# A change to a kernel

A Trainium2 kernel in Tile. Each change is traced through the code before it is run; then its result is given, and at the end why.

## The inputs

From the reference program:

~~~python
kernel_name = 'mk_conv_attn_hybrid_d2_conv_nchw256_2a61af'
~~~

The reference program's inputs, by name, type and shape:

~~~text
x: float32 [8, 256, 32, 32]
L0_conv_norm1_w: float32 [256]
L0_conv_norm1_b: float32 [256]
L0_conv_norm2_w: float32 [256]
L0_conv_norm2_b: float32 [256]
L0_conv_gamma1: float32 [256, 1, 1]
L0_conv_gamma2: float32 [256, 1, 1]
L0_conv_qkv_w: float32 [512, 256]
L0_conv_qkv_g: float32 [512]
L0_conv_qkv_b: float32 [512]
L0_conv_qkv_m: float32 [512]
L0_conv_qkv_v: float32 [512]
L0_conv_pe_w: float32 [256, 1, 3, 3]
L0_conv_pe_g: float32 [256]
L0_conv_pe_b: float32 [256]
L0_conv_pe_m: float32 [256]
L0_conv_pe_v: float32 [256]
L0_conv_proj_w: float32 [256, 256]
L0_conv_proj_g: float32 [256]
L0_conv_proj_b: float32 [256]
L0_conv_proj_m: float32 [256]
L0_conv_proj_v: float32 [256]
L0_conv_pi_w: float32 [1024, 256]
L0_conv_dw_w: float32 [1024, 1, 3, 3]
L0_conv_fft_p: float32 [256, 1, 1, 8, 5]
L0_conv_po_w: float32 [256, 512]
L1_attn_WQ: float32 [256, 256]
L1_attn_WK: float32 [256, 256]
L1_attn_WV: float32 [256, 256]
L1_ffn_Wr: float32 [256, 8]
L1_ffn_br: float32 [8]
L1_ffn_W1: float32 [8, 256, 256]
L1_ffn_b1: float32 [8, 256]
L1_ffn_g1: float32 [8, 256]
L1_ffn_be1: float32 [8, 256]
L1_ffn_m1: float32 [8, 256]
L1_ffn_v1: float32 [8, 256]
L1_ffn_W2: float32 [8, 256, 256]
L1_ffn_b2: float32 [8, 256]
L1_ffn_g2: float32 [8, 256]
L1_ffn_be2: float32 [8, 256]
L1_ffn_m2: float32 [8, 256]
L1_ffn_v2: float32 [8, 256]
L1_ffn_Wo: float32 [8, 256, 256]
L1_ffn_bo: float32 [8, 256]
~~~

## The kernel

This version passes the check below. Parts that the changes do not touch are left out, as marked.

~~~python
import math
from contextlib import ExitStack, suppress
import concourse.bass as bass
import concourse.tile as tile
from concourse import mybir
from concourse.masks import make_identity
from concourse._compat import with_exitstack
F32 = mybir.dt.float32
F32R = mybir.dt.float32r
BF16 = mybir.dt.bfloat16
AF = mybir.ActivationFunctionType
ALU = mybir.AluOpType
AX = mybir.AxisListType
PSUM = bass.MemoryType.PSUM
DRAM = bass.MemoryType.DRAM
P = 128
B, C, H, W = 8, 256, 32, 32
N = H * W
HALF = 512
KC = C // P
NH, KD, HD = 4, 32, 64
HID = 2 * C
NE = 8
PS = 8
NT = N // P
QC = 256
# ... lines 27 to 97 left out
):
# ... lines 99 to 101 left out
    const = ctx.enter_context(tc.tile_pool(name="const", bufs=1))
    dram = ctx.enter_context(tc.tile_pool(name="dram", bufs=1, space=DRAM))
    small = ctx.enter_context(tc.tile_pool(name="small", bufs=4))
# ... lines 105 to 121 left out
    def bn_fold(g, b, m, v, eps, name, extra=None):
# ... lines 123 to 125 left out
        nc.scalar.activation(s, cols(v), AF.Sqrt, bias=eps)
# ... lines 127 to 136 left out
    def transpose_rows(p, width, pT, q0, ps_t):
        nj = width // P
        for j0 in range(0, nj, 4):
            jn = min(4, nj - j0)
            tp = ps_t.tile([P, 4, P], F32, tag="tp", name="tp")
            for j in range(jn):
                nc.tensor.transpose(tp[:, j, :], p[:, (j0 + j) * P : (j0 + j + 1) * P], ident)
            nc.scalar.copy(pT[:, j0 : j0 + jn, q0 : q0 + P], tp[:, :jn, :])
    at_d = dram.tile([P, KC, C], F32, name="at_d")
    t_d = [dram.tile([P, KC, N], F32, tag=f"td{b}", name=f"td{b}") for b in range(B)]
    def layer0_shifted():
        with ExitStack() as l0:
            wpool = l0.enter_context(tc.tile_pool(name="w0g", bufs=1))
            one = l0.enter_context(tc.tile_pool(name="one0g", bufs=1))
            two = l0.enter_context(tc.tile_pool(name="two0g", bufs=2))
            ps_s = l0.enter_context(tc.tile_pool(name="ps_s0g", bufs=2, space=PSUM))
            ps_t = l0.enter_context(tc.tile_pool(name="ps_t0g", bufs=2, space=PSUM))
            ps_m = l0.enter_context(tc.tile_pool(name="ps_m0g", bufs=2, space=PSUM))
# ... lines 155 to 176 left out
            with tc.tile_pool(name="fsetg", bufs=1) as fset:
# ... lines 178 to 201 left out
            def dwconv(dst, p, wname, g):
                d3 = dst.rearrange("p (h w) -> p h w", w=W)
                for k in range(9):
                    src = p[:, k // 3 : k // 3 + H, k % 3 : k % 3 + W]
                    wk = col(wname, 9 * g + k)
                    if k == 0:
                        nc.vector.tensor_scalar_mul(d3, src, wk)
                    else:
                        nc.vector.scalar_tensor_tensor(d3, src, wk, d3, ALU.mult, ALU.add)
            def rms_norm(b, wname, bname):
                xn = one.tile([P, KC, N], F32, tag="xn", name="xn")
                for h in range(2):
                    hs = slice(h * HALF, (h + 1) * HALF)
# ... lines 215 to 221 left out
                    nc.scalar.activation(r, ms, AF.Sqrt, bias=eps_rms)
                    nc.vector.reciprocal(r, r)
                    for k in range(KC):
                        nc.vector.tensor_mul(xn[:, k, hs], t[b][:, k, hs], r)
                        nc.scalar.activation(
                            xn[:, k, hs], xn[:, k, hs], AF.Identity, bias=col(bname, k), scale=col(wname, k)
                        )
                return xn
            def conv1x1(ps, w, o0, src, hs):
                for k in range(KC):
                    nc.tensor.matmul(
                        ps, w[:, k, o0 : o0 + P], src[:, k, hs], start=(k == 0), stop=(k == KC - 1)
                    )
            def attention(b):
# ... lines 236 to 238 left out
                for g in range(4):
                    for h in range(2):
                        hs = slice(h * HALF, (h + 1) * HALF)
                        pq = ps_m.tile([P, HALF], F32, tag="mm", name="pq")
                        conv1x1(pq, qkvw, g * P, xn, hs)
                        dst = qk[:, g, hs] if g < 2 else o[:, g - 2, hs]
                        nc.scalar.activation(
                            dst, pq, AF.Identity, bias=qkv_o[:, g : g + 1], scale=qkv_s[:, g : g + 1]
                        )
                        if g >= 2:
                            nc.gpsimd.tensor_copy(interior(vpad[g - 2], h), dst.rearrange("p (h w) -> p h w", w=W))
                vT = one.tile([P, NT, C], F32, tag="vT", name="vT")
                for g in range(KC):
                    for j0 in range(0, NT, 4):
                        tp = ps_t.tile([P, 4, P], F32, tag="tp", name="tpv")
                        for j in range(4):
                            nc.tensor.transpose(tp[:, j, :], o[:, g, (j0 + j) * P : (j0 + j + 1) * P], ident)
                        nc.vector.tensor_copy(vT[:, j0 : j0 + 4, g * P : (g + 1) * P], tp)
                for g in range(KC):
                    dwconv(o[:, g, :], vpad[g], "pe_w", g)
                    nc.scalar.activation(
                        o[:, g, :], o[:, g, :], AF.Identity, bias=pe_o[:, g : g + 1], scale=pe_s[:, g : g + 1]
                    )
                yield
                for hd in range(NH):
                    kp = slice(hd * KD, (hd + 1) * KD)
                    vp = slice((hd % 2) * HD, (hd % 2 + 1) * HD)
                    for qc in range(N // QC):
                        pT = two.tile([P, NT, QC], F32, tag="pT", name="pT")
                        for qt in range(QC // P):
                            q0 = qc * QC + qt * P
                            s = ps_s.tile([P, N], F32, tag="s", name="s")
                            for h in range(2):
                                hs = slice(h * HALF, (h + 1) * HALF)
# ... lines 273 to 279 left out
                            nc.scalar.activation(pr, s, AF.Exp, bias=nm, accum_out=sm)
# ... lines 281 to 296 left out
                for g in range(KC):
                    for h in range(2):
                        hs = slice(h * HALF, (h + 1) * HALF)
# ... lines 300 to 302 left out
                        nc.scalar.activation(
                            a, pp, AF.Identity, bias=proj_o[:, g : g + 1], scale=proj_s[:, g : g + 1]
                        )
                        nc.gpsimd.tensor_add(t[b][:, g, hs], t[b][:, g, hs], a)
            def ffn(b):
# ... lines 308 to 311 left out
                for g in range(ng):
                    halves = []
                    for side in range(2):
                        og = side * ng + g
                        pad = hpad[side]
                        for h in range(2):
                            hs = slice(h * HALF, (h + 1) * HALF)
                            ph = ps_m.tile([P, HALF], F32, tag="mm", name="ph")
                            conv1x1(ph, piw, og * P, xn, hs)
                            nc.scalar.copy(interior(pad, h), ph.rearrange("p (h w) -> p h w", w=W))
                        dst = two.tile([P, N], F32, tag="conv", name="conv", bufs=3)
                        dwconv(dst, pad, "dw_w", og)
                        halves.append(dst.rearrange("p (n r k c) -> p k n r c", r=PS, k=2, c=W // 2))
# ... lines 325 to 330 left out
                    hid.append(act)
                for n in range(H // PS):
# ... lines 333 to 339 left out
                    nc.scalar.copy(z, pz)
# ... lines 341 to 380 left out
    keep = ctx.enter_context(tc.tile_pool(name="keep", bufs=1))
    pe, act, dve, pool = (InOrder(tc, e) for e in (nc.tensor, nc.scalar, nc.vector, nc.gpsimd))
    t = [None] * B
    with ExitStack() as l0:
        wpool = l0.enter_context(tc.tile_pool(name="w0", bufs=1))
        one = l0.enter_context(tc.tile_pool(name="one0", bufs=1))
        two = l0.enter_context(tc.tile_pool(name="two0", bufs=2))
        ps_s = l0.enter_context(tc.tile_pool(name="ps_s0", bufs=2, space=PSUM))
        ps_o = l0.enter_context(tc.tile_pool(name="ps_o0", bufs=1, space=PSUM))
        ps_m = l0.enter_context(tc.tile_pool(name="ps_m0", bufs=2, space=PSUM))
# ... lines 391 to 468 left out
        def rows(ap):
            return ap.rearrange("p (h w) -> p h w", w=W)
        def tap(dst, p, w, k):
            src = p[:, k // 3 : k // 3 + H, k % 3 : k % 3 + W]
            dve.scalar_tensor_tensor(rows(dst), src, w[:, k : k + 1], rows(dst), ALU.mult, ALU.add)
        OTHERS = (0, 1, 2, 3, 5, 6, 7, 8)
        def rms_norm(b, wname, xn, first=False):
# ... lines 476 to 485 left out
            def sums(h):
# ... lines 487 to 551 left out
        def queries_keys(b):
            att[b] = {"xn": one.tile([P, KC, N], F32, tag="xn", name="xn")}
            yield from rms_norm(b, "n1w", att[b]["xn"], b == 0)
            for g, h in ((0, 0), (1, 0), (1, 1), (0, 1)) if b == 0 else ((0, 0), (0, 1), (1, 0), (1, 1)):
# ... lines 556 to 563 left out
                bias = qkv_o[:, g : g + 1]
                act.activation(hi[:, hs], pq, AF.Identity, bias=bias)
                dve.scalar_tensor_tensor(lo[:, hs], pq, bias, hi[:, hs].bitcast(F32), ALU.add, ALU.subtract)
                if b == 0 and (g, h) == (1, 0):
                    st = att[b]["kst"] = one.tile([P, NH, N], F32R, tag="kst", name="kst")
                    for r in range(4):
                        eng, src = ((dve, hi.bitcast(F32)), (pool, lo))[r // 2]
# ... lines 571 to 577 left out
        def stack(b, parts=((0, slice(0, N)), (1, slice(0, N)))):
            for g, part in parts:
# ... lines 580 to 584 left out
                for r in range(4):
                    src = (hi, lo, hi, lo)[r] if g == 0 else (hi, hi, lo, lo)[r]
# ... lines 587 to 591 left out
        def values(b):
# ... lines 593 to 598 left out
            def take(g):
                assert b == 0 or b - 1 in conved
                bias = qkv_o[:, 2 + g : 3 + g]
# ... lines 602 to 605 left out
            def turn(g, h):
                tp = ps_m.tile([P, 4, P], F32, tag="mm", name="tpv")
# ... lines 608 to 637 left out
        def attend(b, at_once):
            qst, kst, vT = (att[b][n] for n in ("qst", "kst", "vT"))
            nj = NT
            todo, late, sums_of = [], [], {}
# ... lines 642 to 680 left out
            def products():
                c, j, pT = late.pop(0)
                if c not in sums_of:
                    sums_of[c] = (
                        ps_o.tile([P, NH // 2, QC], F32, tag="po", name="po"),
                        ps_o.tile([P, QC], F32, tag="sm", name="sums"),
                    )
                product(*sums_of[c], j, pT)
                return c if j == nj - 1 else None
            def closed(c):
                todo.extend(close(c, *sums_of.pop(c)))
            units = [(c, j) for c in range(N // QC) for j in range(nj)]
            since = 0
            while units:
# ... lines 695 to 697 left out
                for c, j in now:
# ... lines 699 to 703 left out
                    ss.append(s)
                for (c, j), s in zip(now, ss):
# ... lines 706 to 710 left out
                    late.append((c, j, pT))
# ... lines 712 to 725 left out
            att[b]["rest"] = close(done, *sums_of.pop(done))
# ... lines 727 to 731 left out
        def project(b, halves):
            for h in halves:
                hs = slice(h * HALF, (h + 1) * HALF)
                assert b in conved and spreads[b] * QC >= (h + 1) * HALF
                if h == 0:
                    both = ps_s.tile([P, KC, HALF], F32, tag="s", name="pp")
                    pps = [both[:, g, :] for g in range(KC)]
# ... lines 739 to 747 left out
        def norm2(b):
            xn2[b] = one.tile([P, KC, N], F32, tag="xn2", name="xn2")
            for n, us in enumerate(rms_norm(b, "n2w", xn2[b])):
                ready2[b] = n == 6
                yield us
        def group_tile(n):
            if n < ng:
                return two.tile([P, N], F32, tag="hid", name="x1", bufs=ng + 1)
            return two.tile([P, N], F32, tag="conv", name="conv", bufs=3)
        def open_group(b, n, pad):
            assert ready2[b]
            dst = group_tile(n)
            yield pad, dst
            for h in range(2):
                hs = slice(h * HALF, (h + 1) * HALF)
                ph = ps_m.tile([P, HALF], F32, tag="mm", name="ph")
                conv1x1(ph, piw, n * P, xn2[b], hs)
                act.activation(interior(pad, h), rows(ph), AF.Identity, bias=pi_o[:, n : n + 1])
                act.activation(dst[:, hs], ph, AF.Identity, bias=dw_o[:, n : n + 1], scale=dw_w[:, n, 4:5])
                yield
        def group_on_pe(b, n):
# ... lines 769 to 771 left out
            for h in range(2):
                hs = slice(h * HALF, (h + 1) * HALF)
                ph = ps_m.tile([P, HALF], F32, tag="mm", name="ph")
                conv1x1(ph, piw, n * P, xn2[b], hs)
                act.activation(interior(pad, h), rows(ph), AF.Identity, bias=pi_o[:, n : n + 1])
            for k in range(9):
                act.activation(diag[:, k, :], ident, AF.Copy, scale=dw_w[:, n, k : k + 1])
            yield
            dst = group_tile(n)
            r = H // 2
            for h in range(2):
# ... lines 783 to 788 left out
                act.copy(dst[:, h * HALF : (h + 1) * HALF], pc)
                if h == 1:
                    hid_of[b]["h"][n] = dst
                    complete(b)
                yield
        def hidden(b, lead, on_pe=(), alone=False):
            opening = cur = None
            on_dve = [n for n in range(2 * ng) if n not in on_pe]
            for i, us in enumerate(lead):
# ... lines 798 to 809 left out
            for m, n in enumerate(on_dve):
                pad, dst = cur
                for i, k in enumerate(OTHERS):
# ... lines 813 to 821 left out
                    tap(dst, pad, dw_w[:, n, :], k)
                    yield 1.3
                hid["h"][n] = dst
                complete(b)
        def groups_on_pe(b, groups):
            for n in groups:
                yield from group_on_pe(b, n)
        def complete(b):
# ... lines 830 to 833 left out
            gate(b)
        def gate(b):
            hid = hid_of[b]
            while len(hid["out"]) < hid["gelu"] and ng + len(hid["out"]) in hid["h"]:
                g = len(hid["out"])
                prod = two.tile([P, N], F32, tag="hid", name="hid", bufs=ng + 1)
                blocks = prod.rearrange("p (n k r c) -> p k n r c", r=PS, k=2, c=W // 2)
                a, b2 = (hid["h"][j].rearrange("p (n r k c) -> p k n r c", r=PS, k=2, c=W // 2) for j in (g, ng + g))
                for k in range(2):
                    dve.tensor_mul(blocks[:, k], a[:, k], b2[:, k])
                hid["out"].append(prod)
                if hid["alone"]:
                    mix(b, g)
        def gelu_steps(b):
            hid = hid_of[b]
            while hid["gelu"] < ng:
                h1 = hid["h"][hid["gelu"]]
                act.activation(h1, h1, AF.Gelu)
                hid["gelu"] += 1
                gate(b)
# ... lines 854 to 865 left out
        def spectrum(b):
            hid = hid_of[b]["out"]
            nb = H // PS
            def first(n):
                assert len(hid) == ng
                if b in mixed:
                    pz = mixed[b][n // 2][:, n % 2]
                    z = two.tile([P, 2, C], F32, tag="ev", name="zf", bufs=3)
                    act.copy(z, pz)
# ... lines 875 to 881 left out
                act.copy(z, pz)
                return z
            def second(z):
# ... lines 885 to 887 left out
                dve.tensor_mul(gf, pf, filt.unsqueeze(1).to_broadcast([P, 2, C]))
# ... lines 889 to 900 left out
            for n in range(nb + 2):
                if n < nb:
                    z[n] = first(n)
# ... lines 904 to 913 left out
        def weave(main, side, every, rest=True):
            for n, us in enumerate(main):
# ... lines 916 to 920 left out
            if rest:
                yield from side
        def none():
            yield from ()
        def later_on(n, steps):
            for _ in range(n):
                yield 0.0
            yield from steps
# ... lines 929 to 1001 left out
        for i, src in enumerate((wqT, wkT)):
            nc.sync.dma_start(lin[:, i], src.rearrange("(k p) o -> p k o", p=P))
        def scores_matrix():
            for i in range(2):
                tp = ps_m.tile([P, KC, KC, P], F32, tag="mm", name="tpw")
                for g in range(KC):
                    for k in range(KC):
                        pe.transpose(tp[:, g, k, :], lin[:, i, k, g * P : (g + 1) * P], ident)
                act.copy(lin[:, 2 + i], tp.rearrange("p g k d -> p g (k d)"))
                yield 0.5
            pa = ps_m.tile([P, KC, C], F32, tag="mm", name="pa")
            for g in range(KC):
                for k in range(KC):
                    pe.matmul(
                        pa[:, g, :], lin[:, 3, k, g * P : (g + 1) * P], lin[:, 2, k, :], start=(k == 0), stop=(k == KC - 1)
                    )
            act.activation(lin[:, 0], pa, AF.Copy, scale=1.0 / math.sqrt(C))
# ... lines 1019 to 1037 left out
        bad = keep.tile([1, 1], mybir.dt.int32, name="bad")
# ... lines 1039 to 1043 left out
    wm = ctx.enter_context(tc.tile_pool(name="wm", bufs=1))
    wrs = wm.tile([P, KC, NE], F32, name="wrs")
    nc.sync.dma_start(wrs, wr.rearrange("(k p) e -> p k e", p=P))
    brs = wm.tile([1, NE], F32, name="brs")
    nc.sync.dma_start(brs, br)
    wT = wm.tile([4 * NE, N], F32R, name="wT")
    w_of = []
    for e in range(NE):
        w_of.append([])
        for name in ("w1", "w2", "wo"):
            w_ = wm.tile([P, KC, C], F32, tag=f"{name}_{e}", name=f"{name}_{e}")
            w_of[e].append(w_)
    nc.vector.tensor_scalar_mul(wrs, wrs, 1.0 / B)
    sel_ = wm.tile([4 * NE, NE, P], F32, tag="tz0", name="sel_")
    nc.gpsimd.memset(sel_, 0.0)
    for half in range(2):
        nc.gpsimd.affine_select(
            out=sel_, in_=sel_, compare_op=ALU.not_equal, fill=1.0, base=-NE * half,
            pattern=[[-1, NE], [0, P]], channel_multiplier=1,
        )
# ... lines 1064 to 1077 stand in the diff
                a11, a21, a12, a22 = (w_[:, k, g * P : (g + 1) * P] for k in range(KC) for g in range(KC))
                dve.tensor_add(s_[:, 0, :], a21, a22)
                yield
                dve.tensor_sub(s_[:, 1, :], s_[:, 0, :], a11)
                yield
# ... lines 1083 to 1089 stand in the diff
        B4 = src.rearrange("p k (c n) -> p (k c) n", n=QC)
        dve.tensor_sub(T[:, 0:2, :], B4[:, 1::2, :], B4[:, 0:2, :])
        dve.tensor_add(T[:, 2, :], T[:, 1, :], B4[:, 0, :])
        dve.tensor_sub(T[:, 3, :], B4[:, 2, :], T[:, 2, :])
        return T
    feat_d = dram.tile([P, KC, HALF], F32, name="feat_d")
    def gate(h, sums, lg, rows_of):
        nt = NT // 2
        for i in range(nt):
            for k in range(KC):
                pe.matmul(lg[:, i, :], sums[:, k, i * P : (i + 1) * P], wrs[:, k, :], start=(k == 0), stop=False)
            pe.matmul(lg[:, i, :], ones[0:1, :], brs, start=False, stop=True)
        yield 2.0
        ge = wm.tile([P, nt, NE], F32, tag="ge", name="ge", bufs=1)
        gs = wm.tile([P, nt], F32, tag="gs", name="gs", bufs=1)
        dve.tensor_reduce(gs, lg, AX.X, ALU.max)
        dve.tensor_sub(ge, lg, gs.unsqueeze(2).to_broadcast([P, nt, NE]))
        act.activation(ge, ge, AF.Exp)
        yield 1.0
        dve.tensor_reduce(gs, ge, AX.X, ALU.add)
        dve.reciprocal(gs, gs)
        dve.tensor_mul(ge, ge, gs.unsqueeze(2).to_broadcast([P, nt, NE]))
        g4 = wm.tile([P, nt, 4, NE], F32R, tag="g4", name="g4", bufs=1)
        ge = ge.unsqueeze(2).to_broadcast([P, nt, 2, NE])
        dve.tensor_copy(g4[:, :, 0::2, :], ge)
        dve.tensor_sub(g4[:, :, 1::2, :], ge, g4[:, :, 0::2, :].bitcast(F32))
        yield 1.0
        pwT = rows_of()
        for i in range(nt):
            pe.transpose(pwT[:, i * P : (i + 1) * P], g4[:, i].bitcast(F32).rearrange("p a e -> p (a e)"), ident)
        dve.tensor_copy(wT[:, h * HALF : (h + 1) * HALF], pwT)
        yield 0.5
    def load_experts():
        for e in range(NE):
            for w_, src in zip(w_of[e], (w1, w2, wo)):
                nc.sync.dma_start(w_, src[e].rearrange("(k p) o -> p k o", p=P))
    z = {}
    with ExitStack() as l1:
        wpool = l1.enter_context(tc.tile_pool(name="w1", bufs=1))
        one = l1.enter_context(tc.tile_pool(name="one1", bufs=1))
        two = l1.enter_context(tc.tile_pool(name="two1", bufs=2))
        tiny = l1.enter_context(tc.tile_pool(name="tiny1", bufs=4))
        ps_s = l1.enter_context(tc.tile_pool(name="ps_s1", bufs=2, space=PSUM))
        ps_t = l1.enter_context(tc.tile_pool(name="ps_t1", bufs=2, space=PSUM))
        ps_m = l1.enter_context(tc.tile_pool(name="ps_m1", bufs=2, space=PSUM))
# ... lines 1135 to 1138 left out
        at = wpool.tile([P, KC, C], F32, name="at")
        nc.sync.dma_start(at, at_d)
        def load_w(name, src):
            w_ = two.tile([P, KC, C], F32, tag=name, name=name, bufs=1)
            nc.sync.dma_start(w_, src.rearrange("(k p) o -> p k o", p=P))
            return w_
# ... lines 1145 to 1156 left out
        def layer_norm(b, dst, tiles=range(NT)):
# ... lines 1158 to 1160 left out
            for i0 in range(0, n, 2):
                tp = ps_t.tile([P, 2, C], F32, tag="tp", name="tpt")
                for i in range(2):
                    for k in range(KC):
                        c0 = (t0 + i0 + i) * P
                        pe.transpose(tp[:, i, k * P : (k + 1) * P], t[b][:, k, c0 : c0 + P], ident)
                act.copy(zt[:, i0 : i0 + 2, :], tp)
# ... lines 1168 to 1190 left out
            for i0 in range(0, n, 2):
                if i0 + 4 < n:
                    scaled(i0 + 4)
                tp = ps_t.tile([P, KC, 2, P], F32, tag="tp", name="tpz")
                for i in range(2):
                    for k in range(KC):
                        pe.transpose(tp[:, k, i, :], zt[:, i0 + i, k * P : (k + 1) * P], ident)
                act.copy(dst[:, :, i0 * P : (i0 + 2) * P], tp.rearrange("p k i c -> p k (i c)"))
                yield 0.9
        rm_of, rm_d, rb_of = {}, {}, {}
        def statistics(b, dst):
            zt = dst.rearrange("p k n -> p (k n)").rearrange("p (i c) -> p i c", c=C)
            mv = tiny.tile([P, NT, 2], F32, tag="mv", name="mv", bufs=2)
            for i0 in range(0, NT, 2):
                tp = ps_t.tile([P, 2, C], F32, tag="tp", name="tpt")
                for i in range(2):
                    for k in range(KC):
                        c0 = (i0 + i) * P
                        pe.transpose(tp[:, i, k * P : (k + 1) * P], t[b][:, k, c0 : c0 + P], ident)
                act.copy(zt[:, i0 : i0 + 2, :], tp)
# ... lines 1211 to 1227 left out
        def turned(b):
            tp = ps_t.tile([2 * NT, P], F32, tag="tp", name="tpr")
            pe.transpose(tp, rm_of.pop(b).rearrange("p a i -> p (a i)"), ident)
            rmT = tiny.tile([2 * NT, P], F32, tag="rmT", name="rmT", bufs=1)
            act.copy(rmT, tp)
# ... lines 1233 to 1237 left out
        def apply(b, dst):
            rb = rb_of.pop(b)
            for h in range(2):
                hs = slice(h * HALF, (h + 1) * HALF)
                for k in range(KC):
                    dve.tensor_sub(dst[:, k, hs], t[b][:, k, hs], rb[:, 1, hs])
                    yield 0.4
                    dve.tensor_mul(dst[:, k, hs], dst[:, k, hs], rb[:, 0, hs])
# ... lines 1246 to 1249 left out
        def first_norm(b):
            z[b] = two.tile([P, KC, N], F32, tag="z", name="z1")
            yield from layer_norm(b, z[b])
        def keys(b):
            kk = kk_of[b] = two.tile([P, KC, N], F32, tag="kk", name="kk")
            for h in range(2):
                hs = slice(h * HALF, (h + 1) * HALF)
                for g in range(KC):
# ... lines 1258 to 1260 left out
                    act.copy(kk[:, g, hs], pk)
                    yield 1.7
        def values(b):
            v = v_of[b] = two.tile([P, NT, C], F32, tag="v", name="v")
            for j in range(0, NT, 2):
                pv = ps_m.tile([P, 2, C], F32, tag="mm", name="pv")
                for i in range(2):
                    js = slice((j + i) * P, (j + i + 1) * P)
                    for k in range(KC):
                        pe.matmul(pv[:, i, :], z[b][:, k, js], wv_s[:, k, :], start=(k == 0), stop=(k == KC - 1))
                act.copy(v[:, j : j + 2, :], pv)
# ... lines 1272 to 1284 left out
        def second_norm_half(b):
            yield from until((b, HALF // QC - 1))
            nc.sync.dma_start(feat_d, feat[:, :, HALF:])
            hs = slice(0, HALF)
            z2 = two.tile([P, KC, N], F32, tag="z2", name="z2", bufs=1)[:, :, :HALF]
            yield from layer_norm(b, z2, range(NT // 2))
# ... lines 1291 to 1296 left out
        def causal(b):
            for i in range(NT):
                yield from scores(b, i)
                yield from follow()
                if b >= 1:
                    next(sums, None)
        def follow():
            if ready:
                yield from product(*ready.pop(0))
            if late:
                norm(*late.pop(0))
            if len(turns) > 2 or (turns and not late and turns[0][0] == B - 1 and ended):
                b, i = turns.pop(0)
                yield from turn(b, i)
                if i % nq == nq - 1:
                    ready.append((b, i // nq))
        def scores(b, i):
            q0, width = i * P, (i + 1) * P
            s = ps_s.tile([P, N], F32, tag="s", name="s1")
            for h in range(2):
                hs = slice(h * HALF, (h + 1) * HALF)
                for k in range(KC):
                    pe.matmul(s[:, hs], z[b][:, k, q0:width], kk_of[b][:, k, hs], start=(k == 0), stop=(k == KC - 1))
                if h == 0 and b >= 1:
                    next(sums, None)
# ... lines 1322 to 1325 left out
            act.activation(pr[:, :width], s[:, :width], AF.Exp, bias=nm)
            late.append((i, s, pr, width))
            turns.append((b, i))
# ... lines 1329 to 1338 left out
        def turn(b, i):
# ... lines 1340 to 1343 left out
            for j0 in range(0, i + 1, 4):
                jn = min(4, i + 1 - j0)
                tp = ps_t.tile([P, 4, P], F32, tag="tp", name="tp")
                for j in range(jn):
                    pe.transpose(tp[:, j, :], pr[:, (j0 + j) * P : (j0 + j + 1) * P], ident)
                act.copy(pT[b, qc][:, j0 : j0 + jn, qt * P : (qt + 1) * P], tp[:, :jn, :])
# ... lines 1350 to 1364 left out
        def beside(b):
            more = b + 1 < B
            if more:
                z[b + 1] = two.tile([P, KC, N], F32, tag="z", name="z1")
                yield from statistics(b + 1, z[b + 1])
                yield from pause(6)
                turned(b + 1)
                to_all_rows(b + 1)
            if b >= 1:
                yield from until((b - 1, N // QC - 1))
                z2 = two.tile([P, KC, N], F32, tag="z2", name="z2", bufs=1)
                yield from statistics(b - 1, z2)
            else:
                yield from pause(6)
            if more:
                yield from apply(b + 1, z[b + 1])
            else:
                yield from pause(6)
            yield from pause(5)
# ... lines 1384 to 1386 left out
            if more:
                yield from keys(b + 1)
            else:
                yield from pause(6)
            if b >= 1:
                yield from apply(b - 1, z2)
                normed(b - 1, z2)
            if more:
                yield from values(b + 1)
            else:
                yield from second_norm_half(b)
                yield from gate(
                    0, feat, ps_m.tile([P, NT // 2, NE], F32, tag="mm", name="lg"), lambda: ps_t.tile([4 * NE, HALF], F32, tag="tp", name="pwT")
                )
        def last():
            yield from causal(B - 1)
            ended.append(True)
            while turns or ready:
                yield from follow()
        ended = []
        sums = weight_sums(two)
# ... lines 1408 to 1411 left out
                pass
        load_t(2)
        for b in range(B):
            if b == 2:
                z0 = wm.tile([P, KC, HALF], F32, name="z0")
                nc.sync.dma_start(z0, z_d[0][:, :, :HALF])
            if b == 4:
                boT = wm.tile([4 * NE, KC, P], F32R, name="boT")
                bo_g = cols("bo").rearrange("p (e g) -> p g e", g=KC).unsqueeze(2).to_broadcast([P, KC, 2, NE])
                bo4 = wm.tile([P, KC, 4, NE], F32R, name="bo4")
                dve.tensor_copy(bo4[:, :, 0:2, :], bo_g)
                dve.tensor_sub(bo4[:, :, 2:4, :], bo_g, bo4[:, :, 0:2, :].bitcast(F32))
                pb = ps_m.tile([4 * NE, KC, P], F32, tag="mm", name="pbo")
                for g in range(KC):
                    pe.transpose(pb[:, g, :], bo4[:, g].bitcast(F32).rearrange("p a e -> p (a e)"), ident)
                dve.tensor_copy(boT, pb)
                tz0 = column_sums(z0, wm.tile([P, 4, QC], F32, tag="tz0", name="tz0"))
            together(last() if b == B - 1 else causal(b), beside(b), 1.1)
# ... lines 1430 to 1442 stand in the diff
            b11, b21, b22 = src[:, 0, :QC], src[:, 1, :QC], src[:, 1, QC:]
            return [
                [(s_[:, 0, :], T[:, 0, :]), (a11, b11)],
                [(a12, b21), (s_[:, 1, :], T[:, 2, :])],
                [(s_[:, 2, :], b22), (s3, T[:, 1, :])],
                [(a22, T[:, 3, :])],
            ]
        halves = [(h, b) for h in range(2) for b in range(B)]
        pieces = [(h, b, e) for h, b in halves for e in range(NE)]
        zs, ts, tz, gate_of, bias_of, h1_of, h2_of, acc_of = {}, {}, {}, {}, {}, {}, {}, {}
        def cut(h):
            return slice(h * HALF, (h + 1) * HALF)
# ... lines 1455 to 1528 stand in the diff
            def sums():
                h2_of[h, b, e] = h2, column_sums(h2, sums_tile("t2"))
            soon[0].append(gated)
            soon[1].append(sums)
            yield
        def layer3(h, b, e):
            plan = pairs(e, 2, *h2_of.pop((h, b, e)))
            if e == 0:
                acc_of[h, b] = [ps_q.tile([P, 2, QC], F32, tag=f"q{i}", name=f"q{i}") for i in range(4)]
            q = acc_of[h, b]
            if e == NE - 1:
                c = hp.tile([P, 8, QC], F32, tag="qs", name="qs", bufs=1)
            for i, two_ in enumerate(plan):
                for j, (lhs, rhs) in enumerate(two_):
                    pe.matmul(
                        q[i][:, j, :], lhs, rhs, start=(e == 0 and j == 0), stop=(e == NE - 1 and j == len(two_) - 1)
                    )
                if e == NE - 1:
                    to = (2 * i - 2) % 8
                    act.copy(c[:, to : to + len(two_), :], q[i][:, : len(two_), :])
                    if i == 3:
                        close(h, b, c)
                yield
        def close(h, b, c):
            t = ts.pop((h, b))
            dve.tensor_add(c[:, 0:2, :], c[:, 0:2, :], c[:, 7:8, :].to_broadcast([P, 2, QC]))
            dve.tensor_add(c[:, 2:4, :], c[:, 2:4, :], c[:, 1:2, :].to_broadcast([P, 2, QC]))
            dve.tensor_add(c[:, 2, :], c[:, 2, :], c[:, 6, :])
            dve.tensor_add(c[:, 4, :], c[:, 4, :], c[:, 3, :])
            dve.tensor_add(c[:, 6, :], c[:, 6, :], c[:, 3, :])
            t4 = t.rearrange("p k (c n) -> p (k c) n", n=QC)
            dve.tensor_add(t4, t4, c[:, 0::2, :])
            nc.sync.dma_start(ov[b][:, :, cut(h)], t)
        def last_norm():
# ... lines 1563 to 1569 stand in the diff
            mv = hp.tile([P, nt, 2], F32, tag="lmv", name="mv", bufs=1)
# ... lines 1571 to 1577 stand in the diff
                act.copy(zt[:, i0 : i0 + 2, :], tp)
                yield
                for i in range(i0, i0 + 2):
                    st = hp.tile([P, 6], F32, tag="lst", name="st")
                    dve.bn_stats(st, zt[:, i, :])
                    dve.bn_aggr(mv[:, i, :], st)
            y = hp.tile([P, nt], F32, tag="ly", name="y1", bufs=1)
            r = hp.tile([P, nt], F32, tag="lr", name="r1", bufs=1)
            pool.tensor_scalar(y, mv[:, :, 1], LN_EPS, None, ALU.add)
            pool.tensor_tensor(r, y, mhalf, ALU.pow)
            pool.tensor_mul(y, y, r)
            pool.tensor_mul(y, y, r)
            pool.tensor_scalar(y, y, -0.5, 1.5, ALU.mult, ALU.add)
            pool.tensor_mul(r, r, y)
            for _ in range(2):
                yield
            for i0 in range(0, nt, 2):
# ... lines 1595 to 1601 stand in the diff
                act.copy(z2[:, :, i0 * P : (i0 + 2) * P], tp.rearrange("p k i c -> p k (i c)"))
                yield
            nc.sync.dma_start(z_d[B - 1][:, :, HALF:], z2)
# ... lines 1605 to 1625 stand in the diff
            one_ = two_ = three = iter(())
            if n < len(pieces):
                h, b, e = pieces[n]
                i = n // NE
                if b == 0:
                    if e == 2:
                        gated_bias(h)
                if n >= 1 and pieces[n - 1][1] == 0:
# ... lines 1634 to 1643 stand in the diff
                    tz[halves[i + 1]] = column_sums(zs[halves[i + 1]], sums_tile("tz"))
                one_ = layer1(h, b, e)
            if 0 <= n - LAG2 < len(pieces):
                two_ = layer2(*pieces[n - LAG2])
            if n >= LAG3:
                three = layer3(*pieces[n - LAG3])
            now, soon[:] = list(soon), [[], [], []]
            for i in range(4):
                for stage in (one_, two_, three):
                    next(stage, None)
                if i % 2:
                    next(between, None)
                for step in now[i] if i < 3 else ():
                    step()
_ARRAYS = [
    "x", "vecs", "qkv_wT", "proj_wT", "pi_wT", "po_wT", "fft_pT", "wqT", "wkT", "wvT",
    "wr", "br", "w1", "w2", "wo", "c_dft", "c_idft", "c_sel",
]
def _dft_constants(np):
    ps, nv = PS, PS // 2 + 1
    yy, xx = np.meshgrid(np.arange(ps), np.arange(ps), indexing="ij")
    basis, sel = [], []
    for v in range(nv):
        for u in range(ps):
            edge = v in (0, ps // 2)
            if edge and u > ps // 2:
                continue
            alone = edge and u in (0, ps // 2)
            row = np.zeros((ps, nv))
            row[u, v] += 0.5 if edge else 1.0
            if edge:
                row[(-u) % ps, v] += 0.5
            phase = 2.0 * np.pi * (u * yy + v * xx) / ps
            norm = np.sqrt((1.0 if alone else 2.0) / (ps * ps))
            basis.append(norm * np.cos(phase))
            sel.append(row)
            if not alone:
                basis.append(norm * np.sin(phase))
                sel.append(row)
# ... lines 1683 to 1688 left out
    sel = np.concatenate([sel, sel]).T
    return [np.ascontiguousarray(a, dtype=np.float32) for a in (dft, dft.T, sel)]
def kernel(**inputs):
    import numpy as _np
    import concourse.bacc as _bacc
    import concourse.tile as _tile
    from concourse import mybir as _mybir
    from concourse.bass_utils import run_bass_kernel_spmd as _run
# ... lines 1697 to 1702 left out
    def groups(a):
        return a.reshape(-1, P).T
# ... lines 1705 to 1720 left out
    given = {
        "x": i["x"],
        "vecs": _np.concatenate([v[name] for name, _ in _VEC], axis=1),
        "qkv_wT": i[l0 + "qkv_w"][perm].T,
        "proj_wT": i[l0 + "proj_w"].T,
        "pi_wT": i[l0 + "pi_w"].T,
        "po_wT": i[l0 + "po_w"].T,
        "fft_pT": i[l0 + "fft_p"].reshape(C, -1).T,
        "wqT": i["L1_attn_WQ"].T,
        "wkT": i["L1_attn_WK"].T,
        "wvT": i["L1_attn_WV"].T,
        "wr": i[l1 + "Wr"],
        "br": i[l1 + "br"].reshape(1, NE),
# ... lines 1734 to 1742 left out
    for name in _ARRAYS:
        a = _np.ascontiguousarray(given[name])
        arrays[f"in_{name}_dram"] = a
        args.append(nc.dram_tensor(f"in_{name}_dram", a.shape, _mybir.dt.from_np(a.dtype), kind="ExternalInput").ap())
    args.append(nc.dram_tensor("out_0_dram", (B, C, H, W), F32, kind="ExternalOutput").ap())
# ... lines 1748 to 1751 left out
~~~

## The check

Each version is built for the chip and then run in the instruction-level simulator with its race detector on. The run must end, and the outputs must be finite and agree with the reference within bounds. A version can fail by a data race, a semaphore race, a deadlock, NaN or inf, wrong values, a read of memory that it has not written, or a refusal by the build. The simulator fills memory that was never written with NaN and refuses most reads of bytes that still belong to an earlier tile. Tile gives a tile its slot at its first write; tiles of one tag take their slots in the order in which the code first writes them, while other ready work may be reordered; a deadlock over slots is found when the kernel is built. The race detector takes semaphore waits and drains, with what follows from them, as order. Queue order serves between TensorE's matmuls and transposes, except in the row-tile case below; on another engine it does not order a compute instruction's write after an earlier compute instruction's read, whatever the distance. It also counts as data races, when nothing orders them, two engines on one PSUM bank and 32-partition quadrant, reads included; two matmuls from different row tiles of one tiling mode into one bank and quadrant; and two Pool instructions in which different Q7 cores both read or both write the same 16 partitions, the cores being counted from each operand's start partition. A wait on an engine's compute instruction covers its earlier compute instructions. Most reads of SBUF or PSUM bytes last written under another tensor's name are refused, padding included.

## Change 1, to the kernel above

~~~diff
--- before.py
+++ after.py
@@ -1064,14 +1064,12 @@
     sel8 = wm.tile([4 * NE, NE, P], F32R, name="sel8")
     nc.gpsimd.tensor_copy(sel8, sel_)
     sums_of = [[None] * 3 for _ in range(NE)]
-    def seven(e):
-        return e % 2 == 1
     sums_d = dram.tile([NE, 3, P, 3, P], F32, name="sums_d")
     def weight_sums(space):
         for e in range(NE):
-            for l in (0, 1, 2) if seven(e) else (0, 2):
+            for l in range(3):
                 w_ = w_of[e][l]
-                if e == 0:
+                if e == 0 and l != 1:
                     s_ = sums_of[e][l] = wm.tile([P, 3, P], F32, tag=f"ws{e}_{l}", name=f"ws{e}_{l}")
                 else:
                     s_ = space.tile([P, 3, P], F32, tag="ws", name="ws", bufs=2)
@@ -1083,7 +1081,7 @@
                 dve.tensor_sub(a21, a11, a21)
                 yield
                 dve.tensor_sub(s_[:, 2, :], a12, s_[:, 1, :])
-                if e:
+                if e or l == 1:
                     nc.sync.dma_start(sums_d[e, l], s_)
                 yield
     def column_sums(src, T):
@@ -1430,13 +1428,13 @@
         nc.sync.dma_start(u_d[B - 1][:, :, HALF:], t[B - 1][:, :, HALF:])
     with ExitStack() as l2:
         hp = l2.enter_context(tc.tile_pool(name="hp", bufs=2))
-        ps_a = l2.enter_context(tc.tile_pool(name="ps_a2", bufs=2, space=PSUM))
-        ps_b = l2.enter_context(tc.tile_pool(name="ps_b2", bufs=2, space=PSUM))
+        ps_a = l2.enter_context(tc.tile_pool(name="ps_a2", bufs=1, space=PSUM))
+        ps_b = l2.enter_context(tc.tile_pool(name="ps_b2", bufs=1, space=PSUM))
         ps_q = l2.enter_context(tc.tile_pool(name="ps_q2", bufs=1, space=PSUM))
         s1, o1 = bn_fold("g1", "be1", "m1", "v1", eps_moe, "bn1", extra="b1")
         s2, o2 = bn_fold("g2", "be2", "m2", "v2", eps_moe, "bn2", extra="b2")
         def sums_tile(name):
-            return hp.tile([P, 4, QC], F32, tag=name, name=name, bufs=3 if name == "t2" else 2)
+            return hp.tile([P, 4, QC], F32, tag=name, name=name, bufs=2)
         def pairs(e, l, src, T):
             w_, s_ = w_of[e][l], sums_of[e][l]
             a11, s3, a12, a22 = (w_[:, k, g * P : (g + 1) * P] for k in range(KC) for g in range(KC))
@@ -1455,74 +1453,71 @@
         def fetch(i):
             if i < len(halves):
                 h, b = halves[i]
-                ts[h, b] = hp.tile([P, KC, HALF], F32, tag="t", name="te", bufs=3)
+                ts[h, b] = hp.tile([P, KC, HALF], F32, tag="t", name="te", bufs=2)
                 nc.sync.dma_start(ts[h, b], u_d[b][:, :, cut(h)])
         def fetch_z(i):
             if i < len(halves):
                 h, b = halves[i]
                 zs[h, b] = hp.tile([P, KC, HALF], F32, tag="z", name="ze", bufs=2)
                 nc.sync.dma_start(zs[h, b], z_d[b][:, :, cut(h)])
+        flips = [0]
+        def bank(shape, name):
+            flips[0] += 1
+            return ps_b.tile(shape, F32, tag=f"pm{flips[0] % 2}", name=name)
         def gate_rows(h, e):
             wb = gate_of[h, e] = hp.tile([P, HALF], F32, tag=f"wb{e}", name=f"wb{e}", bufs=1)
-            pw = ps_b.tile([P, HALF], F32, tag="pm", name="pw")
+            pw = bank([P, HALF], "pw")
             pe.matmul(pw, sel8[:, e, :], wT[:, cut(h)], start=True, stop=True)
             act.copy(wb, pw)
         def gated_bias(h):
             gb = bias_of[h] = hp.tile([P, KC, HALF], F32, tag="gb", name="gb", bufs=1)
             for g in range(KC):
-                pw = ps_b.tile([P, HALF], F32, tag="pm", name="pg")
+                pw = bank([P, HALF], "pg")
                 pe.matmul(pw, boT[:, g, :], wT[:, cut(h)], start=True, stop=True)
                 act.copy(gb[:, g, :], pw)
         soon = [[], [], []]
-        def by_seven(plan, dst, scale, bias, space, tag):
-            first = hp.tile([P, 2, QC], F32, tag="first", name="first", bufs=3)
-            def of(i):
-                pm = space.tile([P, 2, QC], F32, tag=tag, name=f"{tag}{i}")
-                for j, (lhs, rhs) in enumerate(plan[i]):
-                    pe.matmul(pm[:, j, :], lhs, rhs, start=True, stop=True)
-                return pm
-            def both(x):
-                return x.unsqueeze(1).to_broadcast([P, 2, QC])
-            act.copy(first, of(0))
+        def by_seven(e, l, src, T, dst, scale, bias, space, tag, n):
+            w_, s_ = w_of[e][l], sums_of[e][l]
+            a11, s3, a12, a22 = (w_[:, k, g * P : (g + 1) * P] for k in range(KC) for g in range(KC))
+            b11, b21, b22 = src[:, 0, :QC], src[:, 1, :QC], src[:, 1, QC:]
+            first = hp.tile([P, 2, QC], F32, tag="first", name="first", bufs=2)
+            u = hp.tile([P, QC], F32, tag="u", name="u", bufs=2)
+            q = space.tile([P, 2, QC], F32, tag=f"{tag}{n % 2}", name=f"{tag}q")
+            pe.matmul(q[:, 0, :], a11, b11, start=True, stop=False)
+            pe.matmul(q[:, 1, :], s3, T[:, 1, :], start=False, stop=False)
+            act.copy(first, q)
             yield
-            dve.tensor_add(dst[:, 0:2, :], of(1), both(first[:, 1, :]))
+            pe.matmul(q[:, 0, :], s_[:, 1, :], T[:, 2, :], start=False, stop=False)
+            act.copy(u, q[:, 0, :])
+            p2 = space.tile([P, QC], F32, tag=f"{tag}{(n + 1) % 2}", name=f"{tag}2")
+            pe.matmul(p2, a12, b21, start=True, stop=True)
+            dve.tensor_add(dst[:, 0, :], p2, first[:, 0, :])
+            act.activation(dst[:, 0, :], dst[:, 0, :], AF.Relu, bias=bias[:, 0:1], scale=scale[:, 0:1])
             yield
-            dve.tensor_add(dst[:, 2:4, :], of(2), both(dst[:, 1, :]))
-            dve.tensor_add(dst[:, 1, :], dst[:, 2, :], first[:, 0, :])
-            act.activation(dst[:, 0:2, :], dst[:, 0:2, :], AF.Relu, bias=bias[:, 0:1], scale=scale[:, 0:1])
+            pe.matmul(q[:, 1, :], a22, T[:, 3, :], start=False, stop=True)
+            pe.matmul(q[:, 0, :], s_[:, 0, :], T[:, 0, :], start=False, stop=False)
+            dve.tensor_add(dst[:, 2, :], q[:, 1, :], u)
+            dve.tensor_add(dst[:, 3, :], q[:, 0, :], first[:, 1, :])
+            act.activation(dst[:, 2:4, :], dst[:, 2:4, :], AF.Relu, bias=bias[:, 1:2], scale=scale[:, 1:2])
             yield
-            dve.tensor_add(dst[:, 2, :], dst[:, 3, :], of(3)[:, 0, :])
-            dve.tensor_add(dst[:, 3, :], dst[:, 3, :], first[:, 0, :])
-            act.activation(dst[:, 2:4, :], dst[:, 2:4, :], AF.Relu, bias=bias[:, 1:2], scale=scale[:, 1:2])
+            pe.matmul(q[:, 0, :], s_[:, 2, :], b22, start=False, stop=True)
+            act.activation(dst[:, 1, :], q[:, 0, :], AF.Relu, bias=bias[:, 0:1], scale=scale[:, 0:1])
         def layer1(h, b, e):
             h1 = hp.tile([P, 4, QC], F32, tag="h1", name="h1", bufs=3)
             c = slice(KC * e, KC * e + 2)
-            yield from by_seven(pairs(e, 0, zs[h, b], tz[h, b]), h1, s1[:, c], o1[:, c], ps_a, "pa")
+            yield from by_seven(e, 0, zs[h, b], tz[h, b], h1, s1[:, c], o1[:, c], ps_a, "pa", e)
             h1 = h1.rearrange("p (k c) n -> p k (c n)", k=KC)
             h1_of[h, b, e] = h1, None
             def sums():
                 h1_of[h, b, e] = h1, column_sums(h1, sums_tile("t1"))
-            if seven(e):
-                soon[2].append(sums)
+            soon[2].append(sums)
             yield
         def layer2(h, b, e):
             h1, T = h1_of.pop((h, b, e))
             h2 = hp.tile([P, KC, HALF], F32, tag="h2", name="h2", bufs=3)
-            if seven(e):
-                c = slice(KC * e, KC * e + 2)
-                h2_4 = h2.rearrange("p k (c n) -> p (k c) n", n=QC)
-                yield from by_seven(pairs(e, 1, h1, T), h2_4, s2[:, c], o2[:, c], ps_b, "pm")
-            else:
-                w_ = w_of[e][1]
-                for g in range(KC):
-                    pm = ps_b.tile([P, HALF], F32, tag="pm", name="pm")
-                    for k in range(KC):
-                        pe.matmul(pm, w_[:, k, g * P : (g + 1) * P], h1[:, k, :], start=(k == 0), stop=(k == KC - 1))
-                    c = KC * e + g
-                    act.activation(h2[:, g, :], pm, AF.Relu, bias=o2[:, c : c + 1], scale=s2[:, c : c + 1])
-                    if g == 0:
-                        yield
-                        yield
+            c = slice(KC * e, KC * e + 2)
+            h2_4 = h2.rearrange("p k (c n) -> p (k c) n", n=QC)
+            yield from by_seven(e, 1, h1, T, h2_4, s2[:, c], o2[:, c], ps_b, "pm", e)
             gate = gate_of[h, e].unsqueeze(1).to_broadcast([P, KC, HALF])
             def gated():
                 dve.tensor_mul(h2, h2, gate)
@@ -1563,7 +1558,7 @@
             nt = NT // 2
             both = hp.tile([P, 2, nt, C], F32, tag="qs", name="lastz", bufs=1)
             zt, z2 = both[:, 0], both[:, 1].rearrange("p i c -> p (i c)").rearrange("p (k n) -> p k n", k=KC)
-            x1 = hp.tile([P, KC, HALF], F32, tag="t", name="lastt", bufs=3)
+            x1 = hp.tile([P, KC, HALF], F32, tag="t", name="lastt", bufs=2)
             nc.sync.dma_start(x1, u_d[B - 1][:, :, HALF:])
             sums = hp.tile([P, KC, HALF], F32, tag="z", name="lastf", bufs=2)
             nc.sync.dma_start(sums, feat_d)
@@ -1571,7 +1566,7 @@
             for _ in range(4):
                 yield
             for i0 in range(0, nt, 2):
-                tp = ps_b.tile([P, 2, C], F32, tag="pm", name="tpt")
+                tp = bank([P, 2, C], "tpt")
                 for i in range(2):
                     for k in range(KC):
                         pe.transpose(tp[:, i, k * P : (k + 1) * P], x1[:, k, (i0 + i) * P : (i0 + i + 1) * P], ident)
@@ -1595,7 +1590,7 @@
                 for i in range(i0, i0 + 2):
                     dve.tensor_scalar(zt[:, i, :], zt[:, i, :], mv[:, i, 0:1], r[:, i : i + 1], ALU.subtract, ALU.mult)
                 yield
-                tp = ps_b.tile([P, KC, 2, P], F32, tag="pm", name="tpz")
+                tp = bank([P, KC, 2, P], "tpz")
                 for i in range(2):
                     for k in range(KC):
                         pe.transpose(tp[:, k, i, :], zt[:, i0 + i, k * P : (k + 1) * P], ident)
@@ -1605,21 +1600,21 @@
             dve.tensor_add(sums, sums, z2)
             yield
             yield from gate(
-                1, sums, ps_b.tile([P, nt, NE], F32, tag="pm", name="lg"), lambda: ps_b.tile([4 * NE, HALF], F32, tag="pm", name="pwT")
+                1, sums, bank([P, nt, NE], "lg"), lambda: bank([4 * NE, HALF], "pwT")
             )
         def fetch_sums(e):
-            for l in (0, 1, 2) if seven(e) else (0, 2):
+            for l in range(3) if e else (1,):
                 sums_of[e][l] = hp.tile([P, 3, P], F32, tag=f"ws{e}_{l}", name=f"ws{e}_{l}", bufs=1)
                 nc.sync.dma_start(sums_of[e][l], sums_d[e, l])
         zs[halves[0]] = z0
         fetch_sums(1)
+        fetch_sums(0)
         between = last_norm()
         next(between)
         fetch_sums(2)
         fetch(0)
         for e in range(3, NE):
             fetch_sums(e)
-        fetch(1)
         tz[halves[0]] = tz0
         LAG2, LAG3 = 2, 4
         for n in range(len(pieces) + LAG3):
@@ -1634,10 +1629,8 @@
                     gate_rows(pieces[n - 1][0], pieces[n - 1][2])
                 if e == 1:
                     fetch_z(i + 1)
-                if (i > 1 and e == 1) or (i == 1 and e == 5):
-                    fetch(i + 2)
-                if i == 1 and e == 2:
-                    fetch(2)
+                if e == 6:
+                    fetch(i + 1)
                 if e == 3:
                     dve.tensor_add(ts[h, b], ts[h, b], bias_of[h])
                 if e == 5 and i + 1 < len(halves):
~~~

### Trace

1. Hunks in order.
 - 1064: `seven` goes; `weight_sums` covers l = 0, 1, 2 for every e. Only (0,0) and (0,2) stay in `wm`; (0,1) uses the rotating `ws` tag.
 - 1083: `sums_d[e, l]` is now stored for (0,1) too.
 - 1430: `ps_a` and `ps_b` drop to bufs=1; `t2` drops from 3 to 2.
 - 1455: tag `t` drops from 3 to 2; `bank()` rotates tags `pm1`, `pm0` by `flips`; `by_seven` is rewritten with `q`, `p2`, `u`, `first`; layer 2 always uses it; `soon[2]` is always filled.
 - 1563 and 1571: `x1` bufs=2; `tpt` comes from `bank`.
 - 1595 and 1605: `tpz`, `lg`, `pwT` come from `bank`; `fetch_sums` covers (0,1) and l=1 of even e; `fetch(1)` goes.
 - 1634: `fetch(i + 1)` at e == 6.

2. Algebra of `by_seven`. The old code gave dst0 = a12·b21 + a11·b11. With U = s1·T2 + a11·b11, it gave dst1 = U + s2·b22 + s0·T0, dst2 = U + s3·T1 + a22·T3 and dst3 = U + s3·T1 + s0·T0. In the new code `first` = [a11·b11, s3·T1]; q0 then becomes U and is copied to `u`; dst0 = p2 + first0; q1 gains a22·T3 and dst2 = q1 + u; q0 gains s0·T0 and dst3 = q0 + first1; q0 gains s2·b22 and is dst1. All four match. The Relu columns are 0 for rows 0 and 1, and 1 for rows 2 and 3, as before.

3. Accumulate flags. `q` is 2 × 256 × 4 = 2048 bytes, one bank. The first matmul has `start=True` on q0 and q1 begins with `start=False`. The Trainium skill (PSUM) says the first flag clears the whole bank's bits in the written quadrants, and an unflagged matmul overwrites where the bit is clear. q1 therefore overwrites, and later matmuls add. `p2` has a different tag, so its `start=True` clears another bank. By that page this is legal. A mid-group read by ACT or DVE is allowed when synchronised, and Tile sees it through `q`.

4. PSUM space: `pa0`, `pa1`, `pm0`, `pm1` are four banks and `q0` to `q3` are four: eight in all, which fits. Each pm tag now has one slot, so every lifetime on it matters.

5. SBUF: added are `u` at 2 KiB and four `ws{e}_1` tiles at 1.5 KiB, 8 KiB together. Removed are one `t2` (4 KiB), one `t` (4 KiB) and one `first` (2 KiB), 10 KiB. Inside `hp` the total shrinks.

6. Slots of `t`, two of them: `x1` first, then `fetch(0)`, then `fetch(1)` at n=6. `x1` is last read by the second group of transposes, at n=2 (step 9), so its slot comes free. For half i the close falls at n = 8i+11 and `fetch(i+2)` at n = 8i+14. That closes.

7. `t1` and `t2`: for piece p, `sums` for `t1` runs at n=p+1, i=2, and layer 2 reads it at n=p+2. The tile that reuses its slot belongs to p+2 and is written at n=p+3. `t2` is written at p+3, read at p+4, and its slot is rewritten at p+5. Two slots suffice.

8. `ps_a`: layer 1 of e opens `pa{e%2}` at i=0 and uses it to i=3, with `p2` on the other tag at i=1. The next piece opens the other tag at i=0, after `p2` was read at i=1. Nothing else takes pa tags, so this closes.

9. `ps_b` has other users. Does one of them write a pm tag while layer 2's `q` is open? `last_norm` is advanced once by `next(between)` before the loop, then at i=1 and i=3 of each n. Call 0 stops at the first of the `for _ in range(4)` yields; calls 1, 2, 3 (n=0 i=1, n=0 i=3, n=1 i=1) use up the other three. Call 4 (n=1, i=3) writes the first `tpt`. Call 5 (n=2, i=1) does statistics and writes the second `tpt`.

10. `flips` by hand:
 - n=1: `gate_rows` for piece 0 gives 1, `pm1`. Call 4 gives 2, `pm0`. No layer 2 runs yet.
 - n=2: e == 2 and b == 0, so `gated_bias(0)` gives 3 (`pm1`) and 4 (`pm0`); `gate_rows` gives 5 (`pm1`). All are read by `act.copy` at once.
 - n=2, i=0: layer 2 starts on piece 0, e=0, and `q` takes `pm0`.
 - n=2, i=1: `q[:, 0, :]` gets the s1·T2 matmul; `p2` takes `pm1` and is read. Then call 5 runs `tp = bank([P, 2, C], "tpt")`: flips is 6, tag `pm0`.

11. `q` of tag `pm0` is still open there. Its later accesses include, at i=2, `pe.matmul(q[:, 1, :], a22, ...)` and `pe.matmul(q[:, 0, :], s_[:, 0, :], ...)`, and at i=3, `pe.matmul(q[:, 0, :], s_[:, 2, :], b22, ...)` with the Relu read. The only slot of `pm0` is free after those. The `tpt` transposes, `pe.transpose(tp[:, i, ...], x1...)`, stand ahead of them in code.

12. Could the scheduler run the later `q` matmuls first? Both sets go through `pe`, built by `InOrder(tc, e)`. Its body is left out; its name and its `tc` argument say that each engine's instructions keep code order. Under that order the transposes wait for `q`'s release, and the matmuls that lead to the release stand behind the transposes. `act.copy(zt...)`, which reads `tp`, stands ahead of the closing Relu on `act` as well, a second link of the same cycle. The old code had two slots of one `pm` tag, and no tile stayed open over a yield except `lg`, so it never met this.

13. Is the clash isolated? At n=3 `gate_rows` gives 7. At n=4 it gives 8, layer 2 has e=2 with `q` on `pm0`, and call 9's `tpz` gives 9, `pm1`, after `p2` was read: fine. At n=5 `gate_rows` gives 10, layer 2 has e=3 with `q` on `pm1`, and call 11's `tpz` gives 11, `pm1`: a second clash. So the alternation does not protect `q`.

14. Weight sums: (0,1) is stored by `weight_sums` and fetched by `fetch_sums(0)`. The generator has 24 rounds instead of 20. Whether it is drained before the fetches depends on lines left out, so nothing is concluded.

15. Weighing: arithmetic, flags, space and the SBUF rotations hold. The first fault met is the single slot of `pm0` at n=2, i=1, asked for by `tpt` while `q` of layer 2 is open. With in-order PE issue it closes a cycle on every schedule, and a slot deadlock is found at the build. The remaining doubt is the unseen body of `InOrder`. A deadlock is the forecast.

Verdict before the run: it deadlocks (chance of passing: 8 in 100).

### Result

The version deadlocked.

~~~text
DeadlockException: Deadlock detected!
Tile tpt_24851 (needed by I-24852, InstMatmult from kernel.py::73) is waiting for a slot of tag 'pm0' of pool 'ps_b2' (bufs=1); all of that tag's slots are held by pmq_24829.
Tile te_25093 (needed by I-25094, InstDMACopy from kernel.py::1457) is waiting for a slot of tag 't' of pool 'hp' (bufs=2); all of that tag's slots are held by lastt_24709, te_24720.
Tile ze_25301 (needed by I-25302, InstDMACopy from kernel.py::1462) is waiting for a slot of tag 'z' of pool 'hp' (bufs=2); all of that tag's slots are held by lastf_24711, ze_24776.
If the tiles on a line above must be live at the same time, raise bufs= for their tag or give some of them another tag.
  line 1741, in kernel: with _tile.TileContext(nc) as tc:
~~~

## Trying a fix

Steps 10 to 12 found it: `tpt_24851` asks for the one slot of `pm0` held by `pmq_24829`; the `te` and `ze` lines are later fetches. Layer 2's `q` sits on `pm{n % 2}` in round `n`, so each `bank` tile needs the other tag, including step 13's clash.

~~~diff
--- before.py
+++ after.py
@@ -1463,5 +1463,4 @@
         flips = [0]
         def bank(shape, name):
-            flips[0] += 1
             return ps_b.tile(shape, F32, tag=f"pm{flips[0] % 2}", name=name)
         def gate_rows(h, e):
@@ -1619,4 +1618,5 @@
         LAG2, LAG3 = 2, 4
         for n in range(len(pieces) + LAG3):
+            flips[0] = n + 1
             one_ = two_ = three = iter(())
             if n < len(pieces):
~~~

`LAG2` and `NE` are even, so layer 2's `q` has the parity of `n` and `bank` always the other. `p2` shares that tag but is read before `between` runs. `lg` alone crosses a yield: written at n=6, i=1 on `pm1`, read at i=3, before n=7 opens `q` there. Slots of `t` and `z` then come free. Unproven remain the mid-group reads and continuing `q[:, 0, :]` after the `stop=True` on `q[:, 1, :]`. Chance of passing: 84 in 100.

The patched version stopped with an error in the simulator.

~~~text
RuntimeError: Attempt to read from psum tensor paq_24755 but that data is in the middle of an accumulation group. 
~~~

### A second try, on top of the first

The first cause held: the build passes now, and the simulator shows a second fault that the deadlock hid. It refuses a read of `paq_24755`, layer 1's `q`, inside an accumulation group. In the change's `by_seven` both first matmuls have `stop=False`, and `act.copy(first, q)` reads at once. The later reads of `q[:, 0, :]` for `u` and `dst[:, 3, :]` interrupt the same sum, and layer 2 repeats all this on `pmq`. One repair is to have every read follow a closed group. Putting `stop=True` before each read would still resume the sum with `start=False`, which nothing printed shows to be accepted. Closed pairs from `pairs`, with the sums carried in `first` and `dst`, avoid that. Each pair stays on layer 2's own tag except at i=1, since `lg` holds the other across n=6, i=1 to i=3.

~~~diff
--- before.py
+++ after.py
@@ -1477,29 +1477,24 @@
         soon = [[], [], []]
         def by_seven(e, l, src, T, dst, scale, bias, space, tag, n):
-            w_, s_ = w_of[e][l], sums_of[e][l]
-            a11, s3, a12, a22 = (w_[:, k, g * P : (g + 1) * P] for k in range(KC) for g in range(KC))
-            b11, b21, b22 = src[:, 0, :QC], src[:, 1, :QC], src[:, 1, QC:]
+            plan = pairs(e, l, src, T)
             first = hp.tile([P, 2, QC], F32, tag="first", name="first", bufs=2)
-            u = hp.tile([P, QC], F32, tag="u", name="u", bufs=2)
-            q = space.tile([P, 2, QC], F32, tag=f"{tag}{n % 2}", name=f"{tag}q")
-            pe.matmul(q[:, 0, :], a11, b11, start=True, stop=False)
-            pe.matmul(q[:, 1, :], s3, T[:, 1, :], start=False, stop=False)
-            act.copy(first, q)
+            def of(i):
+                pm = space.tile([P, 2, QC], F32, tag=f"{tag}{(n + (i == 1)) % 2}", name=f"{tag}{i}")
+                for j, (lhs, rhs) in enumerate(plan[i]):
+                    pe.matmul(pm[:, j, :], lhs, rhs, start=True, stop=True)
+                return pm
+            def both(x):
+                return x.unsqueeze(1).to_broadcast([P, 2, QC])
+            act.copy(first, of(0))
             yield
-            pe.matmul(q[:, 0, :], s_[:, 1, :], T[:, 2, :], start=False, stop=False)
-            act.copy(u, q[:, 0, :])
-            p2 = space.tile([P, QC], F32, tag=f"{tag}{(n + 1) % 2}", name=f"{tag}2")
-            pe.matmul(p2, a12, b21, start=True, stop=True)
-            dve.tensor_add(dst[:, 0, :], p2, first[:, 0, :])
-            act.activation(dst[:, 0, :], dst[:, 0, :], AF.Relu, bias=bias[:, 0:1], scale=scale[:, 0:1])
+            dve.tensor_add(dst[:, 0:2, :], of(1), both(first[:, 1, :]))
             yield
-            pe.matmul(q[:, 1, :], a22, T[:, 3, :], start=False, stop=True)
-            pe.matmul(q[:, 0, :], s_[:, 0, :], T[:, 0, :], start=False, stop=False)
-            dve.tensor_add(dst[:, 2, :], q[:, 1, :], u)
-            dve.tensor_add(dst[:, 3, :], q[:, 0, :], first[:, 1, :])
+            dve.tensor_add(dst[:, 2:4, :], of(2), both(dst[:, 1, :]))
+            dve.tensor_add(dst[:, 1, :], dst[:, 2, :], first[:, 0, :])
+            act.activation(dst[:, 0:2, :], dst[:, 0:2, :], AF.Relu, bias=bias[:, 0:1], scale=scale[:, 0:1])
+            yield
+            dve.tensor_add(dst[:, 2, :], dst[:, 3, :], of(3)[:, 0, :])
+            dve.tensor_add(dst[:, 3, :], dst[:, 3, :], first[:, 0, :])
             act.activation(dst[:, 2:4, :], dst[:, 2:4, :], AF.Relu, bias=bias[:, 1:2], scale=scale[:, 1:2])
-            yield
-            pe.matmul(q[:, 0, :], s_[:, 2, :], b22, start=False, stop=True)
-            act.activation(dst[:, 1, :], q[:, 0, :], AF.Relu, bias=bias[:, 0:1], scale=scale[:, 0:1])
         def layer1(h, b, e):
             h1 = hp.tile([P, 4, QC], F32, tag="h1", name="h1", bufs=3)
~~~

Every product pair is closed before its read, with the arithmetic of the passing kernel, and no `by_seven` PSUM tile crosses a yield. `first` lives from i=0 to i=3 in two layers, so its two slots come free before the next round. At n=6, i=3 `of(3)` uses `pm0` while `lg` holds `pm1`. SBUF shrinks by `u`. All experts stay on seven products. The remaining risk is the left-out lines around `weight_sums` and the bounds with more layers taken by seven. Chance of passing: 88 in 100.

The patched version passed the check.

The run after the first try got past the build, so separating the tags by round ends the deadlock. The passing run shows that closed groups satisfy the simulator. It tests the separation of the tags again only through `lg`, since no tile of `by_seven` now stays open over a yield. The first try was too strict in saying that each `bank` tile needs the other tag: those of `gate_rows` and `gated_bias` are filled and read before layer 2 opens its `q`, so only the tiles that `last_norm` takes at i=1 need it. The two patches cure both faults for the check; they were not run on a chip. It gives up the change's sums in PSUM across trips: `first` and `dst` carry them again. Layer 1 and layer 2 share `by_seven`, so both are mended. The alternation at i=1 was not tested alone.

## Why change 1 failed

Two rules decide the case. Tiles of one tag are first written in code order, and with one slot a later tile waits for the release of the earlier one. That wait becomes a deadlock when the release itself stands behind the later tile's instructions, as `q`'s does on an in-order PE. In the lines before, every `pm` tile but `lg` was filled and read without a yield between, and the second slot served the others while `lg` was open. The simulator also refuses a read of PSUM inside an open accumulation group; the second run shows it. The old `by_seven` used `start=True, stop=True` on every product.

On a chip. The build stops while the instructions are being ordered, so no program exists and nothing reaches a chip.

The trace in hindsight. The forecast of a deadlock was right, and steps 9 to 12 decided it. Step 13's second clash holds in the recount too: call 11 falls at n=5, i=1, while layer 2's `q` is open on `pm1`. Step 12 rested on the left-out body of `InOrder`; the reported deadlock fits that reading. Step 6's free slot depended on `last_norm` progressing. Step 3 allowed a synchronised read in the middle of a group. The Trainium skill's page on PSUM says that the hardware allows one, but the simulator refuses it, so step 15's "flags" did not hold for the check. Step 14 left the draining of the weight sums open; the patched version passed with those 24 rounds.

To carry over. When a rotating PSUM pool is split into single-slot tags and one tile stays open over yields, list every other user of those tags at each interleaving point and check for every trip that its tag differs from the open tile's, or keep a spare slot. A shared running count can drift against the trip number, so it has to be traced. Then check each read of an accumulating tile: with matmuls like these, the simulator refuses it while its group is open.
